# A change to a kernel

A Trainium2 kernel in raw Bass. Each change is traced through the code before it is run; then its result is given, and at the end why.

## The inputs

From the reference program:

~~~python
kernel_name = 'mk_xattn_ffn_d4_seqx_r8_f45ad8'
~~~

The reference program's inputs, by name, type and shape:

~~~text
x: float32 [4, 256, 128]
ctx_1024: float32 [4, 256, 128]
_lenS2: int32 [4]
mask_BxS2_bf1: bool [4, 256]
mask_1x1xSxS2_if1: int32 [1, 1, 256, 256]
L0_xattn_W_q: float32 [128, 128]
L0_xattn_W_k: float32 [128, 128]
L0_xattn_W_v: float32 [128, 128]
L0_xattn_W_o: float32 [128, 128]
L0_ffn_shared_w1: float32 [512, 128]
L0_ffn_shared_b1: float32 [512]
L0_ffn_shared_w2: float32 [128, 512]
L0_ffn_shared_b2: float32 [128]
L0_ffn_router_w: float32 [8, 128]
L0_ffn_router_b: float32 [8]
L0_ffn_spec_w1: float32 [8, 512, 128]
L0_ffn_spec_b1: float32 [8, 512]
L0_ffn_spec_w2: float32 [8, 128, 512]
L0_ffn_spec_b2: float32 [8, 128]
L1_xattn_wq: float32 [128, 128, 8]
L1_xattn_wk: float32 [128, 128, 8]
L1_xattn_wv: float32 [128, 128, 8]
L1_xattn_bu: float32 [128, 8]
L1_xattn_bv: float32 [128, 8]
L1_xattn_wo: float32 [128, 8, 128]
L1_xattn_pos_w: float32 [128, 128]
L1_ffn_g1: float32 [128]
L1_ffn_be1: float32 [128]
L1_ffn_mix_w: float32 [128, 128]
L1_ffn_mix_b: float32 [128]
L1_ffn_g2: float32 [128]
L1_ffn_be2: float32 [128]
L1_ffn_router_w: float32 [128, 8]
L1_ffn_w1: float32 [8, 128, 512]
L1_ffn_b1: float32 [8, 512]
L1_ffn_w2: float32 [8, 512, 128]
L1_ffn_b2: float32 [8, 128]
L2_xattn_w_q: float32 [128, 128]
L2_xattn_w_k: float32 [128, 128]
L2_xattn_w_v: float32 [128, 128]
L2_xattn_w_o: float32 [128, 128]
L2_ffn_Wr: float32 [128, 8]
L2_ffn_W1: float32 [8, 128, 512]
L2_ffn_W2: float32 [8, 512, 128]
L3_xattn_Wq: float32 [128, 128]
L3_xattn_bq: float32 [128]
L3_xattn_Wk: float32 [128, 128]
L3_xattn_bk: float32 [128]
L3_xattn_Wv: float32 [128, 128]
L3_xattn_bv: float32 [128]
L3_xattn_Wo: float32 [128, 128]
L3_xattn_bo: float32 [128]
L3_ffn_wr: float32 [128, 8]
L3_ffn_br: float32 [8]
L3_ffn_w1: float32 [8, 128, 512]
L3_ffn_b1: float32 [8, 512]
L3_ffn_w2: float32 [8, 512, 128]
L3_ffn_b2: float32 [8, 128]
~~~

## The kernel

This version passes the check below. Parts that the changes do not touch are left out, as marked.

~~~python
import concourse.bass as bass
from concourse import mybir
from contextlib import ExitStack
B, S, D = 4, 256, 128
TOK = B * S
NT = TOK // 128
F, E = 512, 8
FC = F // 128
H1 = 8
BH1 = B * H1
POS = 128
WIN = 2 * S - 1
# ... lines 13 to 15 left out
L1_NEG = -3.0e38
NARROW = {"a0": (8, 16, 0.25), "a2": (16, 8, float(8 ** -0.5)), "a3": (16, 8, 1.0)}
LAYER_OF = {"a0": 0, "a2": 1, "a3": 2}
PAIRS = ((0, 0), (0, 1), (1, 0), (1, 1), (0, 2), (2, 0))
# ... lines 20 to 25 stand in the diff
    ALU, ACT, AX = mybir.AluOpType, mybir.ActivationFunctionType, mybir.AxisListType
    ctx = ExitStack()
    with ctx:
        def sb(name, shape, dt=fp32):
            return ctx.enter_context(nc.sbuf_tensor(name, shape, dt))
        made = {}
        def sem(name):
            if name not in made:
                made[name] = ctx.enter_context(nc.semaphore(name.replace(".", "_")))
            return made[name]
# ... lines 36 to 39 left out
        narrow = {k: B * h for k, (h, _, _) in NARROW.items()}
        COUNTS = {n: [("a0", c("a0")), ("a2", c("a2")), ("a3", c("a3"))] for n, c in {
            **dict.fromkeys(("k", "kt", "v", "va", "q", "qt", "qp"), lambda k: 2), "kp": lambda k: 1,
            **dict.fromkeys(("S", "nm", "e", "T", "pv"), lambda k: narrow[k]),
# ... lines 44 to 51 stand in the diff
        inner = lambda keys: [f"{k}.{hf}" for hf in range(2) for k in keys]
        norms = halves(("a0", "f0", "a1")) + inner(("f1", "f1b", "f1c")) + halves(("a2", "f2", "a3", "f3"))
        COUNTS |= {"mv": [(k, 1) for k in norms], "rstd": [(k, 1) for k in norms], "xn": [(k, 4) for k in norms]}
        turns = halves(("ctx", "a0", "f0", "a1")) + inner(("f1", "f1n")) + halves(("a2", "f2", "a3", "f3"))
        COUNTS |= {n: [(k, 1) for k in turns] for n in ("tr", "nT")}
        COUNTS["x"] = [("a0", B), ("a1", NT), ("a2", B), ("a3", B)]
        def at(key, name, v):
            base = 0
            for k, total in COUNTS[name]:
                if k == key:
                    assert 0 < v <= total, (key, name, v)
                    return sem(name), base + v
                base += total
            raise KeyError(key)
# ... lines 66 to 73 left out
        xn = place("xn", 0, [128, NT, D])
        xm = sb("xm", [128, NT, D])
        nT = [place("nT0", 4096, [128, TOK]), sb("nT1", [128, TOK])]
        cx = sb("cx", [128, NT, D])
        cT = sb("cT", [128, TOK])
        W = sb("W", [128, 9, 2 * F])
        aw = sb("aw", [128, 12, D])
        big = sb("big", [128, 18432])
        late = sb("late", [128, 8192])
        P = [place(f"P{i}", 8192 + 2048 * i, [128, 2, S]) for i in range(2)]
        PTs = [place(f"PTs{i}", 12288 + 2048 * i, [128, 2, S]) for i in range(2)]
        ident = sb("ident", [128, 128])
        identb = sb("identb", [128, 128], bf16)
        lowert = sb("lowert", [128, E, E])
        half = sb("half", [128, NT])
        stats = sb("stats", [128, NT, 6])
        mv = sb("mv", [128, NT, 2])
        rstd = sb("rstd", [128, NT])
# ... lines 92 to 109 left out
        b1 = sb("b1", [128, 3, 9 * FC])
        b2 = sb("b2", [9, 3, D])
        mixw = sb("mixw", [128, D])
        lg = sb("lg", [128, NT, E])
        sel = sb("sel", [128, NT, E])
        ex = sb("ex", [128, NT, E])
        tmax = sb("tmax", [128, NT])
        tsum = sb("tsum", [128, NT])
        comb = sb("comb", [128, NT, 9])
# ... lines 119 to 140 left out
        WQ = xm
        QF = late[:, 7168:8192].rearrange("p (s t) -> p s t", s=2)
        PWf = QT
# ... lines 144 to 149 stand in the diff
        bank = [ctx.enter_context(nc.psum_tensor(f"bank{i}", [128, 512], fp32)) for i in range(8)]
        M = [6, 7]
        PVB = [4, 5, M[1]]
        def bank_of(name, usual):
            return 7 if name in ("f1.0", "f1n.0") else M[usual]
# ... lines 155 to 161 stand in the diff
        def bias_step(key, hf):
            return 5 if (key, hf) == ("f1", 0) else 3
        AFTER = dict(zip(ORDER, ORDER[1:]))
        SLOTLOAD = {"f0": 1, "f1": 2, "f2": 3, "f3": 4}
        def x_ready(eng, key, hf=1):
            n = len(ORDER) if key == "out" else ORDER.index(key)
            if n == 0:
                eng.wait_ge(sem("ld.x"), 16)
            elif ORDER[n - 1] in FFN:
                eng.wait_ge(*at(ORDER[n - 1], "acc", (hf + 1) * FFN[ORDER[n - 1]][0]))
            elif ORDER[n - 1] == "a1":
                eng.wait_ge(*at("a1", "x", B + 2 * (hf + 1)))
            else:
                eng.wait_ge(*at(ORDER[n - 1], "x", 2 * (hf + 1)))
        @block.sync
        def _(sp):
            sp.dma_start(cx[:, :, :], A["ctx"].rearrange("(t p) d -> p t d", p=128)).then_inc(sem("ld.ctx"), 16)
            sp.dma_start(aw[:, 0:4, :], A["aw"][0:4].rearrange("w i o -> i w o")).then_inc(sem("ld.aw"), 16)
            sp.dma_start(x[:, :, :], A["x"].rearrange("(t p) d -> p t d", p=128)).then_inc(sem("ld.x"), 16)
            sp.dma_start(leni[:, :], bass.AP(A["lens"].tensor, 0, [[0, 128], [1, B]])).then_inc(sem("ld.lens"), 16)
            def expert(key, e):
# ... lines 183 to 188 stand in the diff
            small = [(m2i[:, :, :], A["mask2"].rearrange("(t p) k -> p t k", p=128)),
                     (m1u[:, :], A["mask1"]),
                     (qkb[:, :], A["qkb"]),
                     (rows[:, :, :], bass.AP(A["rows"].tensor, 0, [[0, 128], [D, 7], [1, D]])),
                     (rb[:, :, :], bass.AP(A["rb"].tensor, 0, [[0, 128], [E, 2], [1, E]])),
# ... lines 194 to 201 stand in the diff
                sp.dma_start(dst, src).then_inc(sem("ld.small"), 16)
            sp.dma_start(aw[:, 4:12, :], A["aw"][4:12].rearrange("w i o -> i w o")).then_inc(sem("ld.aw2"), 16)
            def stack(key, side, half=None):
                H, d, _ = NARROW[key]
                n = LAYER_OF[key]
                cols = slice(0, TOK) if half is None else slice(512 * half, 512 * (half + 1))
                dst = (Qs, Ks)[side]
                if side:
                    sp.wait_ge(*at(key, "kp", 1))
                    if key == "a3":
                        sp.wait_ge(*at("a2", "S", narrow["a2"]))
# ... lines 213 to 219 left out
                src = scratch[side].rearrange("(h i) c t -> i h c t", i=d)
# ... lines 221 to 225 left out
            sp.dma_start(Ks[MASK_ROW:MASK_ROW + 1, 1:8, :], Ks[MASK_ROW:MASK_ROW + 1, 0:1, :].broadcast_to([1, 7, TOK]))\
              .then_inc(sem("ld.mask"), 16)
# ... lines 228 to 231 left out
            sp.wait_ge(*at("a0", "pv", narrow["a0"]))
            sp.wait_ge(sem("c.masks"), 1)
            for i, n in enumerate(("wqT", "wkT", "wvT", "wo")):
                sp.dma_start(wide[:, i], A[f"a1.{n}"]).then_inc(sem("ld.wide"), 16)
            sp.dma_start(WQ[:, :, :], A["a1.wq"]).then_inc(sem("ld.wide"), 16)
            sp.wait_ge(*at("f0", "comb", 2))
# ... lines 238 to 243 stand in the diff
                    if e == 4:
# ... lines 245 to 253 stand in the diff
            def link(ins):
                chain[0] += 1
                ins.then_inc(sem("pool.chain"), 1)
                pool.wait_ge(sem("pool.chain"), chain[0])
            link(pool.memset(ident[:, :], 0.0))
            link(pool.affine_select(out=ident[:, :], in_=ident[:, :], compare_op=ALU.not_equal, fill=1.0, base=0,
                                    pattern=[[-1, 128]], channel_multiplier=1))
            pool.tensor_copy(identb[:, :], ident[:, :]).then_inc(sem("c.ident"), 1)
            pool.wait_ge(sem("c.ident"), 1)
# ... lines 263 to 266 left out
            link(pool.iota(qpos[:, :].rearrange("p (b t) -> p b t", t=2), pattern=[[0, B], [128, 2]], base=0,
                           channel_multiplier=1, allow_small_or_imprecise_dtypes=True))
            link(pool.memset(lowert[:, :, :], 1.0))
            pool.affine_select(out=lowert[:, :, :], in_=lowert[:, :, :], compare_op=ALU.is_gt, fill=0.0, base=0,
# ... lines 271 to 276 stand in the diff
                pool.wait_ge(*at(name, "mv", 1))
# ... lines 278 to 283 stand in the diff
                    pool.memset(Qs[96:128, 0:8, :], 1.0).then_inc(sem("c.rows"), 1)
                    pool.wait_ge(sem("c.rows"), 1)
                if name == "f1c.1":
                    pool.wait_ge(sem("a1.o"), 2 * BH1)
# ... lines 288 to 293 stand in the diff
            v = nc.vector
            def link(ins):
                chain[0] += 1
                ins.then_inc(sem("dve.chain"), 1)
                dve.wait_ge(sem("dve.chain"), chain[0])
            def norm_stats(key, hf, src):
                n = norms.index(f"{key}.{hf}")
                if n:
                    dve.wait_ge(*at(norms[n - 1], "xn", 4))
                for t in range(4 * hf, 4 * hf + 4):
                    ins = v.bn_stats(stats[:, t, :], src[:, t, :])
                link(ins)
                for t in range(4 * hf, 4 * hf + 4):
                    ins = v.bn_aggr(mv[:, t, :], stats[:, t, :])
                ins.then_inc(sem("mv"), 1)
# ... lines 309 to 315 stand in the diff
                dve.wait_ge(*at(key, "qt", hf + 1))
                split(QT, slice(512 * hf, 512 * (hf + 1)), "qp")
            def row(i, n=NT):
                return rows[:, i:i + 1, :].broadcast_to([128, n, D])
            def mask_row():
                dve.wait_ge(sem("ld.lens"), 16)
# ... lines 322 to 351 left out
            def values(key):
                H, d, _ = NARROW[key]
# ... lines 354 to 366 left out
            def attention(key):
# ... lines 368 to 386 left out
                def normalise(g):
                    b, j = g // G, g % G
                    src = bank[PVB[g % 3]][:, 256:512].rearrange("p (t h w) -> p t h w", t=2, w=32)
# ... lines 390 to 410 left out
                for i in range(n + 17):
                    if i < n:
                        dve.wait_ge(*at(key, "S", i + 1))
                        v.tensor_reduce(negmax[:, i % 4, :], bank[i % 2][:, :].rearrange("p (t k) -> p t k", t=2),
                                        AX.X, ALU.max, negate=True).then_inc(sem("nm"), 1)
# ... lines 416 to 421 left out
                    if i == 1:
                        x_ready(dve, key, 1)
                        norm_stats(key, 1, x)
                    if i == 3:
# ... lines 426 to 442 stand in the diff
                link(v.tensor_copy(nH[:, cols], nT[1][:, cols]))
                v.tensor_tensor(nL[:, cols], nT[1][:, cols], nH[:, cols].bitcast(fp32), ALU.subtract).then_inc(sem("np"), 1)
            def split_weights(key, u):
                e = u % FFN[key][0]
                if u >= 2:
                    dve.wait_ge(*at(key, "up", FC * (u - 1)))
                elif key == "f1":
                    dve.wait_ge(sem("a1.o"), 2 * BH1)
                else:
                    before = ORDER[ORDER.index(key) - 1]
                    dve.wait_ge(*at(before, "pv", narrow[before]))
                dve.wait_ge(sem(f"w.slot{e}"), 32 * SLOTLOAD[key] if e < 8 else 32)
                link(v.tensor_copy(wH[u % 2][:, :], W[:, e, 0:F]))
                v.tensor_tensor(wL[u % 2][:, :], W[:, e, 0:F], wH[u % 2][:, :].bitcast(fp32), ALU.subtract).then_inc(sem("wp"), 1)
            def router(key, hf):
                nE, keep = FFN[key]
                ts = slice(4 * hf, 4 * hf + 4)
                n = [4, E]
                lgh, exh, selh, combh = lg[:, ts, :], ex[:, ts, :], sel[:, ts, :], comb[:, ts, 0:E]
                tmaxh, tsumh = tmax[:, ts], tsum[:, ts]
                ca, cb = cmp_a[:, ts], cmp_b[:, ts]
                dve.wait_ge(*at(key, "lg", hf + 1))
                src = bank[bank_of(f"{key}.{hf}", 0)][:, 0:4 * E].rearrange("p (t e) -> p t e", e=E)
                if key in ("f0", "f3"):
                    r = int(key == "f3")
                    v.tensor_tensor(lgh, src, rb[:, r:r + 1, :].broadcast_to([128, 4, E]), ALU.add).then_inc(sem("lgc"), 1)
                else:
                    v.tensor_copy(lgh, src).then_inc(sem("lgc"), 1)
                dve.wait_ge(*at(key, "lgc", hf + 1))
                if keep == 2:
                    link(v.tensor_reduce(tmaxh, lgh, AX.X, ALU.max))
                    v.tensor_tensor(exh, lgh, tmaxh.unsqueeze(2).broadcast_to([128, 4, E]), ALU.subtract).then_inc(sem("d"), 1)
                other = lgh.unsqueeze(2).broadcast_to([128, 4, E, E])
                own = lgh.unsqueeze(3).broadcast_to([128, 4, E, E])
                v.tensor_tensor(ca, other, own, ALU.is_gt)
                link(v.tensor_tensor(cb, other, own, ALU.is_equal))
                link(v.tensor_tensor(cb, cb, lowert[:, :, :].unsqueeze(1).broadcast_to([128, 4, E, E]), ALU.mult))
# ... lines 480 to 486 stand in the diff
                if key == "f1":
                    link(v.tensor_reduce(tsumh, exh, AX.X, ALU.add))
                link(v.tensor_tensor(selh, selh, exh, ALU.mult))
                if key != "f1":
# ... lines 491 to 496 stand in the diff
                res = big[:, 10240:10240 + WIN]
                link(v.tensor_copy(PW[0][:, 0:WIN], pw))
                link(v.tensor_tensor(res, pw, PW[0][:, 0:WIN], ALU.subtract))
                link(v.tensor_copy(PW[1][:, 0:WIN], res))
                v.tensor_tensor(PW[2][:, 0:WIN], res, PW[1][:, 0:WIN], ALU.subtract).then_inc(sem("a1.pw"), 1)
            def ffn(key):
                nE, keep = FFN[key]
# ... lines 504 to 533 left out
                    ins.then_inc(sem("acc"), 1)
# ... lines 535 to 612 left out
            def inner_layer(hf, stage):
                ts = slice(4 * hf, 4 * hf + 4)
# ... lines 615 to 636 left out
                elif stage == 4:
                    norm_apply("f1c", hf, xm, xn)
                    dve.wait_ge(*at(f"f1c.{hf}", "xn", 4))
                    link(v.tensor_tensor(xn[:, ts, :], xn[:, ts, :], row(3, 4), ALU.mult))
                    v.tensor_tensor(xn[:, ts, :], xn[:, ts, :], row(4, 4), ALU.add).then_inc(sem("f1.n2"), 1)
            for key in ORDER:
                if key in NARROW:
# ... lines 644 to 651 stand in the diff
            def load_table(key, func):
                i = ORDER.index(key)
                act.wait_ge(sem("c.rest"), 1)
                a.activation(warm[:, i:i + 1], half[:, 0:1], func)
            def copy_T(key, hf, dst):
                act.wait_ge(*at(f"{key}.{hf}", "tr", 1))
                a.activation(dst[:, 512 * hf:512 * (hf + 1)], bank[bank_of(f"{key}.{hf}", hf if key == "ctx" else 0)][:, :], ACT.Copy).then_inc(sem("nT"), 1)
# ... lines 659 to 666 left out
                ins.then_inc(sem("qt"), 1)
            def router(key, hf):
                if FFN[key][1] == 2:
# ... lines 670 to 675 stand in the diff
                for c in range(2):
                    act.wait_ge(*at(key, "k", c + 1))
                    kt = KT[:, 512 * c:512 * (c + 1)]
# ... lines 679 to 683 left out
            def attention(key):
                H, d, scale = NARROW[key]
# ... lines 686 to 690 left out
                ffn_key = AFTER[key]
                load_table(key, ACT.Exp)
                for i in range(n + 17):
                    if i < n:
# ... lines 695 to 697 left out
                        for t in range(2):
                            ins = a.activation(P[i % 2][:, t, :], bank[i % 2][:, 256 * t:256 * (t + 1)], ACT.Exp,
                                               bias=negmax[:, i % 4, t:t + 1])
# ... lines 701 to 707 left out
                    if i >= 8 and (i - 8) % 4 == 0 and (i - 8) // 4 < n // 4:
# ... lines 709 to 712 left out
                        a.activation(Os[g % 2][:, :], bank[PVB[g % 3]][:, 0:256], ACT.Copy).then_inc(sem("oe"), 1)
                    if i >= H + 10 and (i - H - 10) % H == 0 and (i - H - 10) // H < B:
# ... lines 715 to 718 left out
                        a.activation(attT[b % 2][:, :], bank[6][:, 0:256], ACT.Copy).then_inc(sem("ate"), 1)
                    if i == 6:
                        copy_T(key, 1, nT[0])
                    if i == 8:
# ... lines 723 to 728 stand in the diff
                    dst = (AQK, CVO)[i // 2][:, 4 * (i % 2):4 * (i % 2) + 4, :]
                    ins = a.activation(dst, bank[M[i % 2]][:, :].rearrange("p (h m) -> p h m", h=4), ACT.Copy)
                else:
                    ins = a.activation(bst[:, 0, :], bank[M[0]][:, 0:H1], ACT.Copy, scale=float(D) ** -0.5)
                ins.then_inc(sem("a1.w"), 1)
            def ffn(key, nTk):
                nE, keep = FFN[key]
                bi = {"f0": 0, "f1": 1, "f3": 2}.get(key)
                func = {"f0": ACT.Gelu_apprx_tanh, "f1": ACT.Silu, "f2": ACT.Relu, "f3": ACT.Gelu}[key]
                act.wait_ge(sem("ld.small"), SMALL)
                load_table(key, func)
                nxt = AFTER.get(key)
                for u in range(2 * nE):
                    hf, e = divmod(u, nE)
                    for c in range(FC):
                        act.wait_ge(*at(key, "up", FC * u + c + 1))
                        if c == 0 and u >= 2:
                            act.wait_ge(*at(key, "down", u - 1))
                        dst = hid[u % 2][:, c, :]
                        if bi is None:
                            ins = a.activation(dst, bank[c][:, :], func)
                        else:
                            ins = a.activation(dst, bank[c][:, :], func, bias=b1[:, bi, FC * e + c:FC * e + c + 1])
                        ins.then_inc(sem("h"), 1)
                    if u == 0:
                        router(key, 0)
                    if key == "f1":
                        if u == 3:
                            copy_T("f1", 1, nT[0])
                        if u == 6:
                            copy_T("f1n", 1, nT[1])
                    elif u == 2:
                        copy_T(key, 1, nT[1])
                    if u == (7 if key == "f1" else 3):
                        router(key, 1)
                    if e == bias_step(key, hf) + 1 and key != "f2":
                        act.wait_ge(*at(key, "cT", hf + 1))
                        a.activation(combT[0:nE, 512 * hf:512 * (hf + 1)], bank[M[1]][0:nE, :], ACT.Copy)\
                            .then_inc(sem("cTe"), 1)
                    if key == "f0" and 6 <= u < 11:
                        wide_weights(u - 6)
                    if u == KV_STEP.get(key, 99) + 1:
                        project(NEXT[key])
                    if u == nE + 3 and nxt:
                        copy_T(nxt, 0, nT[0])
                    if u == nE + 4 and nxt in NARROW:
                        queries(nxt, 0)
            def wide_attention():
# ... lines 777 to 780 left out
                for qh in range(2):
                    for m in range(2 * H1):
# ... lines 783 to 785 left out
                        if m < H1:
# ... lines 787 to 791 left out
                            a.activation(QF[:, k % 2, :], bank[4 + m % 4][:, :], ACT.Identity,
                                         bias=bst[:, 1, h:h + 1], scale=scale)
                            a.activation(Q1[0].rearrange("p q (b h) -> p b q h", h=H1)[:, :, :, h], src, ACT.Identity,
                                         bias=bst[:, 1, h:h + 1], scale=scale).then_inc(sem("a1.qf"), 1)
                        else:
                            a.activation(T1.rearrange("p q (b h) -> p b q h", h=H1)[:, :, :, h], src, ACT.Identity,
                                         bias=bst[:, 0, h:h + 1], scale=scale).then_inc(sem("a1.te"), 1)
# ... lines 799 to 810 left out
                    for j in range(33):
# ... lines 812 to 820 left out
                        if j >= 1:
# ... lines 822 to 825 left out
                            a.activation(PTs[k % 2][:, 0, :], bank[2 + k % 2][:, 0:256], ACT.Copy).then_inc(sem("a1.pte"), 1)
                        if qh and j == 27:
                            copy_T("f1", 0, nT[0])
            for key in ORDER:
                if key in NARROW:
# ... lines 831 to 840 stand in the diff
            reader = {}
            def take(k):
                if k in reader:
                    pe.wait_ge(*reader.pop(k))
                return bank[k]
            def turn(key, hf, src, ready):
                k = bank_of(f"{key}.{hf}", hf if key == "ctx" else 0)
                dst = take(k)
# ... lines 849 to 859 stand in the diff
                mm(dst[:, :], aw[:, 4 * LAYER_OF[key], :], nT[0][:, 512 * hf:512 * (hf + 1)], start=True, stop=True).then_inc(sem("q"), 1)
                reader[M[1 - hf]] = at(key, "qt", hf + 1)
            def logits(key, hf):
                nTk = nT[1]
                pe.wait_ge(sem("ld.small"), SMALL)
                pe.wait_ge(*at(f"{'f1n' if key == 'f1' else key}.{hf}", "nT", 1))
                k = bank_of(f"{key}.{hf}", 0)
                dst = take(k)
                for i in range(4):
                    t = 4 * hf + i
                    ins = mm(dst[:, E * i:E * (i + 1)], nTk[:, 128 * t:128 * (t + 1)], rw[:, int(key[1]), :], start=True, stop=True)
                ins.then_inc(sem("lg"), 1)
                reader[k] = at(key, "lgc", hf + 1)
# ... lines 873 to 892 left out
            def up(key, u):
# ... lines 894 to 903 left out
                    ins.then_inc(sem("up"), 1)
                    reader[c] = at(key, "h", FC * u + c + 1)
            def attention(key):
# ... lines 907 to 935 left out
                    ins.then_inc(sem("S"), 1)
# ... lines 937 to 943 left out
                    ins.then_inc(sem("T"), 1)
# ... lines 945 to 976 left out
                for i in range(n + 17):
# ... lines 978 to 987 left out
                    if i >= H + 11 and (i - H - 11) % H == 0 and (i - H - 11) // H < B:
                        out_project((i - H - 11) // H)
                    if i == 6:
# ... lines 991 to 1002 stand in the diff
                if i < 4:
                    l, r = ((WQT, WKT), (WVT, WO))[i // 2]
                    for j in range(4):
# ... lines 1006 to 1010 left out
                ins.then_inc(sem("a1.pre"), 1)
                reader[M[i % 2]] = (sem("a1.w"), i + 1)
            def ffn(key, nTk):
                nE, keep = FFN[key]
                nxt = AFTER.get(key)
                def down(u):
# ... lines 1017 to 1025 left out
                    ins.then_inc(sem("down"), 1)
# ... lines 1027 to 1040 left out
                    ins.then_inc(sem("b2"), 1)
# ... lines 1042 to 1071 left out
                    turn("f1", hf, xm, lambda t: (sem("f1.n"), hf + 1))
# ... lines 1073 to 1168 left out
                            inner_layer(0, (26, 29, 33).index(j))
            for key in ORDER:
                if key in NARROW:
# ... lines 1172 to 1181 stand in the diff
    from concourse.bass_utils import run_bass_kernel_spmd
    g = {k: np.asarray(v) for k, v in inputs.items()}
    T = lambda a, *p: np.ascontiguousarray(np.transpose(a, p or None))
    row = np.arange(WIN) - (S - 1) + POS // 2
    row = np.clip(np.where(row < 0, row + POS, row), 0, POS - 1)
    cols = lambda a: np.ascontiguousarray(a.reshape(-1, 128).T)
# ... lines 1188 to 1190 left out
    a = {
# ... lines 1192 to 1205 left out
        "f0.w1": np.concatenate([T(g["L0_ffn_spec_w1"], 0, 2, 1), T(g["L0_ffn_shared_w1"])[None]]),
        "f0.w2": np.concatenate([T(g["L0_ffn_spec_w2"], 0, 2, 1), T(g["L0_ffn_shared_w2"])[None]]),
        "f0.b1": cols(np.concatenate([g["L0_ffn_spec_b1"], g["L0_ffn_shared_b1"][None]])),
# ... lines 1209 to 1215 stand in the diff
    for name, v in a.items():
        dram = "in_" + name.replace(".", "_")
        arrays[dram] = np.ascontiguousarray(v)
# ... lines 1219 to 1223 left out
~~~

## The check

Each version is built for the chip and then run in the instruction-level simulator with its race detector on. The run must end, and the outputs must be finite and agree with the reference within bounds. A version can fail by a data race, a semaphore race, a deadlock, NaN or inf, wrong values, a read of memory that it has not written, or a refusal by the build. The simulator fills memory that was never written with NaN and refuses most reads of bytes that still belong to an earlier tile.

## Change 1, to the kernel above

~~~diff
--- before.py
+++ after.py
@@ -20,6 +20,14 @@
 MASK_ROW = 96
 ROWS = {"a0": 128, "a2": 96, "a3": 96}
 FFN = {"f0": (9, 2), "f1": (8, 2), "f2": (8, 2), "f3": (8, 1)}
+DENSE = ("f0", "f1", "f2")
+CAP = TOK
+MORE = TOK // 128 - 1
+BLOCKS = E + MORE
+ROWW = 2 * D + 1
+GROUPS = E + 1
+WEXT = FC + D
+NOWHERE = 1 << 20
 def build(nc, A, out):
     fp32, bf16, i32, u8 = mybir.dt.float32, mybir.dt.bfloat16, mybir.dt.int32, mybir.dt.uint8
     fp32r = mybir.dt.float32r
@@ -44,8 +52,9 @@
             "pte": lambda k: narrow[k] - act_evacuations(narrow[k]), "pta": lambda k: act_evacuations(narrow[k]),
             **dict.fromkeys(("oe", "ot", "att"), lambda k: narrow[k] // 4),
             **dict.fromkeys(("attT", "ate", "out"), lambda k: B)}.items()}
-        COUNTS |= {n: [(k, c(k)) for k in ("f0", "f1", "f2", "f3")] for n, c in {
-            **dict.fromkeys(("lg", "lgc", "comb"), lambda k: 2), **dict.fromkeys(("d", "ex"), lambda k: 2 * int(FFN[k][1] == 2)),
+        COUNTS |= {n: [(k, 2) for k in FFN] for n in ("lg", "lgc")}
+        COUNTS |= {n: [(k, c(k)) for k in DENSE] for n, c in {
+            "comb": lambda k: 2, **dict.fromkeys(("d", "ex"), lambda k: 2 * int(FFN[k][1] == 2)),
             **dict.fromkeys(("up", "h"), lambda k: 2 * FC * FFN[k][0]), **dict.fromkeys(("down", "acc", "wp"), lambda k: 2 * FFN[k][0]), "np": lambda k: 2,
             **dict.fromkeys(("cT", "cTe", "b2", "b2a"), lambda k: 0 if k == "f2" else 2)}.items()}
         halves = lambda keys: [f"{k}.{hf}" for k in keys for hf in range(2)]
@@ -144,6 +153,30 @@
         PW = [KT[:, 256 * i:256 * (i + 1)].bitcast(bf16) for i in range(3)]
         QR = [Os[i][:, :] for i in range(2)]
         GT = [att[i][:, 0, :] for i in range(2)]
+        zrow = sb("zrow", [128, ROWW])
+        idx = sb("idx", [128, NT], i32)
+        oneh = sb("oneh", [128, NT, E], bf16)
+        send = late[:, 4608:4608 + NT * ROWW].rearrange("p (t c) -> p t c", c=ROWW)
+        hidB = [late[:, 6664 + 512 * i:7176 + 512 * i].rearrange("p (c t) -> p c t", c=FC) for i in range(2)]
+        xmw = xm[:, :, :].rearrange("p t d -> p (t d)")
+        before, every = (xmw[:, 64 * i:64 * (i + 1)].bitcast(bf16) for i in range(2))
+        fullw = xmw[:, 128:184].rearrange("p (e m) -> p e m", e=E)
+        startw = xmw[:, 184:248].rearrange("p (j e) -> p j e", e=E)
+        ebase = xmw[:, 248:256]
+        jrow, jblk, jexp = (xmw[:, 256 + 64 * i:256 + 64 * i + MORE * GROUPS].rearrange("p (j e) -> p j e", e=GROUPS) for i in range(3))
+        slot = xmw[:, 448:480].rearrange("p (t e) -> p t e", e=E)
+        w56 = xmw[:, 480:536].rearrange("p (e m) -> p e m", e=E)
+        more, first = (xmw[:, 544 + 16 * i:544 + 16 * i + GROUPS] for i in range(2))
+        last9 = xmw[:, 576:585]
+        pre = xmw[:, 592:664].rearrange("p (e f) -> p e f", f=E)
+        inlo, inhi, rowv = (xmw[:, 672 + 64 * i:672 + 64 * i + MORE * GROUPS].rearrange("p (j e) -> p j e", e=GROUPS) for i in range(3))
+        plan = xmw[:, 864:864 + 2 * MORE].bitcast(i32)
+        got = [big[:, ROWW * j:ROWW * (j + 1)] for j in range(BLOCKS)]
+        wmore = [big[:, 3856 + 1156 * j:3856 + 1156 * (j + 1)] for j in range(MORE)]
+        wext = big[:, 11948:11948 + E * WEXT].rearrange("p (e c) -> p e c", c=WEXT)
+        xgT = [big[:, 13004 + 128 * i:13132 + 128 * i] for i in range(2)]
+        yB = [big[:, 13260 + 128 * i:13388 + 128 * i] for i in range(3)]
+        sent = nc.dram_tensor("rows_scratch", [(E + 1) * CAP, ROWW], fp32, kind="Internal").ap()
         nL, nH = (place(n, 4096 * i, [128, TOK], fp32r) for i, n in enumerate(("nL", "nH")))
         wH, wL = ([place(f"{n}{i}", o + 2048 * i, [128, F], fp32r) for i in range(2)] for n, o in (("wH", 8192), ("wL", 12288)))
         scratch = nc.dram_tensor("parts_scratch", [2, 128, 3, TOK], bf16, kind="Internal").ap()
@@ -155,7 +188,7 @@
         def out_bank(qh, b):
             return 6 if qh else 6 + b % 2
         block = ctx.enter_context(nc.Block())
-        SMALL = 16 * 15
+        SMALL = 16 * 13
         ORDER = ["a0", "f0", "a1", "f1", "a2", "f2", "a3", "f3"]
         NEXT = {"f1": "a2", "f2": "a3"}
         KV_STEP = {"f1": 8, "f2": 5}
@@ -183,6 +216,9 @@
                 prev = {"f1": "f0", "f2": "f1", "f3": "f2"}.get(key)
                 if prev and e < FFN[prev][0]:
                     sp.wait_ge(*at(prev, "down", FFN[prev][0] + e + 1))
+                if key == "f3":
+                    sp.dma_start(W[:, e, :], A["f3.wx"][e, :, 0:2 * F]).then_inc(sem(f"w.slot{e}"), 16)
+                    return
                 sp.dma_start(W[:, e, 0:F], A[f"{key}.w1"][e]).then_inc(sem(f"w.slot{e}"), 16)
                 sp.dma_start(W[:, e, F:2 * F].rearrange("p (c d) -> p c d", c=FC),
                              A[f"{key}.w2"][e].rearrange("(c p) d -> p c d", p=128)).then_inc(sem(f"w.slot{e}"), 16)
@@ -194,8 +230,7 @@
                      (rw[:, :, :], A["rw"].rearrange("l d e -> d l e")),
                      (b1[:, 0, :], A["f0.b1"]),
                      (b1[:, 1, 0:8 * FC], A["f1.b1"]),
-                     (b1[:, 2, 0:8 * FC], A["f3.b1"]),
-                     (b2[:, 0, :], A["f0.b2"]), (b2[0:8, 1, :], A["f1.b2"]), (b2[0:8, 2, :], A["f3.b2"]),
+                     (b2[:, 0, :], A["f0.b2"]), (b2[0:8, 1, :], A["f1.b2"]),
                      (mixw[:, :], A["mixw"]),
                      (bub[:, 0, :], A["bu"]), (bub[:, 1, :], A["bv"])]
             for dst, src in small:
@@ -238,6 +273,9 @@
             sp.dma_start(PWf[:, 0:WIN], A["a1.pos"]).then_inc(sem("ld.pos"), 16)
             for e in range(8):
                 expert("f1", e)
+            sp.wait_ge(sem("c.zrow"), 1)
+            sp.dma_start(sent.rearrange("(p r) c -> p r c", p=128),
+                         zrow[:, :].unsqueeze(1).broadcast_to([128, (E + 1) * CAP // 128, ROWW])).then_inc(sem("ld.zrow"), 16)
             for key, nxt in (("a2", "f2"), ("a3", "f3")):
                 stack(key, 1)
                 for e in range(8):
@@ -245,9 +283,21 @@
                         stack(key, 0, 0)
                     expert(nxt, e)
                 stack(key, 0, 1)
-            x_ready(sp, "out")
-            sp.dma_start(out.rearrange("(t p) d -> p t d", p=128), x[:, :, :]).then_inc(sem("stored"), 16)
-            sp.wait_ge(sem("stored"), 16)
+            sp.wait_ge(*at("a3", "S", narrow["a3"]))
+            sp.dma_start(wext[:, :, :], A["f3.wx"][:, :, 2 * F:].rearrange("e p c -> p e c")).then_inc(sem("f3.wext"), 16)
+            sp.wait_ge(sem("f3.sent"), 16 * NT)
+            for e in range(E):
+                sp.dma_start(got[e], sent[CAP * e:CAP * e + 128, :]).then_inc(sem(f"f3.got{e}"), 16)
+            sp.wait_ge(sem("f3.plan"), 1)
+            for j in range(MORE):
+                r0 = sp.value_load(plan[0:1, j:j + 1], min_val=0, max_val=GROUPS * CAP - 128)
+                sp.dma_start(got[E + j], sent[bass.ds(r0, 128), :]).then_inc(sem(f"f3.got{E + j}"), 16)
+            for j in range(MORE):
+                e0 = sp.value_load(plan[0:1, MORE + j:MORE + j + 1], min_val=0, max_val=E - 1)
+                sp.dma_start(wmore[j], A["f3.wx"].rearrange("e p c -> p e c")[:, bass.ds(e0, 1), :].rearrange("p e c -> p (e c)"))\
+                  .then_inc(sem(f"f3.w{j}"), 16)
+            for i in range(3):
+                sp.wait_ge(sem(f"stored{i}"), 16 * len(range(i, BLOCKS, 3)))
         @block.gpsimd
         def _(pool):
             chain = [0]
@@ -271,6 +321,9 @@
                                pattern=[[1, E], [-1, E]], channel_multiplier=0).then_inc(sem("c.rest"), 1)
             pool.wait_ge(sem("c.rest"), 1)
             link(pool.memset(comb[:, :, :], 1.0))
+            link(pool.memset(zrow[:, 0:2 * D], 0.0))
+            pool.memset(zrow[:, 2 * D:ROWW].bitcast(i32), NOWHERE).then_inc(sem("c.zrow"), 1)
+            pool.wait_ge(sem("c.zrow"), 1)
             pool.memset(Va[:, :, :, :], 0.0).then_inc(sem("c.Va"), 1)
             def layer_norm_rstd(name):
                 ts = slice(4 * int(name[-1]), 4 * int(name[-1]) + 4)
@@ -278,6 +331,31 @@
                 link(pool.tensor_scalar(rstd[:, ts], mv[:, ts, 1], LN_EPS, None, ALU.add))
                 pool.tensor_tensor(rstd[:, ts], rstd[:, ts], half[:, ts], ALU.pow).then_inc(sem("rstd"), 1)
                 pool.wait_ge(*at(name, "rstd", 1))
+            def route_tables():
+                pool.wait_ge(*at("f2", "down", 16))
+                pool.wait_ge(*at("f1", "acc", 16))
+                pool.iota(send[:, :, 2 * D:ROWW].bitcast(i32), pattern=[[128, NT], [0, 1]], base=0, channel_multiplier=1)\
+                    .then_inc(sem("f3.ids"), 1)
+                link(pool.memset(every, 1.0))
+                link(pool.memset(before, 1.0))
+                link(pool.affine_select(out=before, in_=before, compare_op=ALU.is_gt, fill=0.0, base=0,
+                                        pattern=[[1, 128]], channel_multiplier=-1))
+                flat = dict(base=0, channel_multiplier=0, allow_small_or_imprecise_dtypes=True)
+                link(pool.iota(fullw, pattern=[[0, E], [128, MORE]], **{**flat, "base": 128}))
+                link(pool.iota(ebase, pattern=[[CAP, E]], **flat))
+                link(pool.iota(jrow, pattern=[[128, MORE], [CAP, GROUPS]], **{**flat, "base": 128}))
+                link(pool.iota(jblk, pattern=[[1, MORE], [0, GROUPS]], **flat))
+                link(pool.iota(jexp, pattern=[[0, MORE], [1, GROUPS]], **flat))
+                link(pool.memset(jexp[:, :, E:GROUPS], 0.0))
+                pool.memset(more[:, E:GROUPS], 99.0).then_inc(sem("f3.tables"), 1)
+            def send_rows(hf):
+                pool.wait_ge(sem("f3.idx"), hf + 1)
+                pool.wait_ge(sem("f3.xc"), hf + 1)
+                pool.wait_ge(sem("f3.ids"), 1)
+                pool.wait_ge(sem("ld.zrow"), 16)
+                for t in range(4 * hf, 4 * hf + 4):
+                    pool.indirect_dma_start(sent, bass.IndirectOffsetOnAxis(idx[:, t:t + 1], 0), send[:, t, :], None)\
+                        .then_inc(sem("f3.sent"), 16)
             for name in norms:
                 layer_norm_rstd(name)
                 if name == "a0.0":
@@ -288,6 +366,14 @@
                     link(pool.memset(Va[:, :, :, :], 0.0))
                     pool.memset(big[:, 0:16384], 0.0).then_inc(sem("c.zero"), 1)
                     pool.wait_ge(sem("c.zero"), 1)
+                if name == "a3.1":
+                    route_tables()
+                if name in ("f3.0", "f3.1"):
+                    send_rows(int(name[-1]))
+            for j in range(BLOCKS):
+                pool.wait_ge(sem("f3.y"), j + 1)
+                pool.indirect_dma_start(out, bass.IndirectOffsetOnAxis(got[j][:, 2 * D:ROWW].bitcast(i32), 0), yB[j % 3], None,
+                                        bounds_check=TOK - 1, oob_is_err=False).then_inc(sem(f"stored{j % 3}"), 16)
         @block.vector
         def _(dve):
             chain = [0]
@@ -309,7 +395,7 @@
             def norm_apply(key, hf, src, dst):
                 dve.wait_ge(*at(f"{key}.{hf}", "rstd", 1))
                 for t in range(4 * hf, 4 * hf + 4):
-                    v.tensor_scalar(dst[:, t, :], src[:, t, :], mv[:, t, 0:1], rstd[:, t:t + 1],
+                    v.tensor_scalar(dst[:, t, 0:D], src[:, t, :], mv[:, t, 0:1], rstd[:, t:t + 1],
                                     ALU.subtract, ALU.mult).then_inc(sem("xn"), 1)
             def query_parts(key, hf):
                 dve.wait_ge(sem("st.w"), 16 * (3 * LAYER_OF[key] + 1))
@@ -426,17 +512,19 @@
                         norm_apply(key, 1, x, xn)
                     if i == 9:
                         query_parts(key, 1)
-                    if i in (n + 6, n + 8):
+                    if i in (n + 6, n + 8) and ffn_key in DENSE:
                         split_weights(ffn_key, (i - n - 6) // 2)
                     if i == 2 * H + 13:
                         x_ready(dve, ffn_key, 0)
                         norm_stats(ffn_key, 0, x)
                     if i == 2 * H + 14:
-                        norm_apply(ffn_key, 0, x, xn)
-                    if i == 2 * H + 18:
+                        norm_apply(ffn_key, 0, x, xn if ffn_key in DENSE else send)
+                    if i == 2 * H + 18 and ffn_key in DENSE:
                         split_input(ffn_key, 0)
-                    if i == n + 16:
+                    if i == (n + 16 if ffn_key in DENSE else 2 * H + 20):
                         router(ffn_key, 0)
+                    if i == 2 * H + 23 and ffn_key not in DENSE:
+                        rows_of(0)
             def split_input(key, hf):
                 cols = slice(512 * hf, 512 * (hf + 1))
                 dve.wait_ge(*at(f"{'f1n' if key == 'f1' else key}.{hf}", "nT", 1))
@@ -480,7 +568,7 @@
                 link(v.tensor_tensor(ca, ca, cb, ALU.add))
                 link(v.tensor_reduce(selh, ca, AX.X, ALU.add))
                 if keep == 1:
-                    v.tensor_scalar(combh, selh, float(keep), None, ALU.is_lt).then_inc(sem("comb"), 1)
+                    v.tensor_scalar(oneh[:, ts, :], selh, float(keep), None, ALU.is_lt).then_inc(sem("f3.sel"), 1)
                     return
                 link(v.tensor_scalar(selh, selh, float(keep), None, ALU.is_lt))
                 dve.wait_ge(*at(key, "ex", hf + 1))
@@ -491,6 +579,57 @@
                     link(v.tensor_reduce(tsumh, selh, AX.X, ALU.add))
                 link(v.reciprocal(tsumh, tsumh))
                 v.tensor_tensor(combh, selh, tsumh.unsqueeze(2).broadcast_to([128, 4, E]), ALU.mult).then_inc(sem("comb"), 1)
+            def rows_of(hf):
+                ts = slice(4 * hf, 4 * hf + 4)
+                dve.wait_ge(sem("f3.cum"), hf + 1)
+                dve.wait_ge(sem("f3.tables"), 1)
+                link(v.tensor_tensor(slot, bank[M[0]][:, 0:4 * E].rearrange("p (t e) -> p t e", e=E),
+                                     ebase.unsqueeze(1).broadcast_to([128, 4, E]), ALU.add))
+                link(v.tensor_tensor(slot, slot, oneh[:, ts, :], ALU.mult))
+                with nc.allow_low_precision(reason="whole numbers below 2^24"):
+                    v.tensor_reduce(idx[:, ts], slot, AX.X, ALU.add).then_inc(sem("f3.idx"), 1)
+            def plan_blocks():
+                n = bank[M[0]][:, 64:64 + E]
+                grid = [128, MORE, GROUPS]
+                link(v.tensor_tensor(w56, n.unsqueeze(2).broadcast_to([128, E, MORE]), fullw, ALU.is_gt))
+                link(v.tensor_reduce(more[:, 0:E], w56, AX.X, ALU.add))
+                link(v.tensor_tensor(pre[:, 0:E, :], more[:, 0:E].unsqueeze(1).broadcast_to([128, E, E]), lowert[:, :, :], ALU.mult))
+                link(v.tensor_copy(pre[:, E, :], more[:, 0:E]))
+                link(v.tensor_reduce(first, pre, AX.X, ALU.add))
+                link(v.tensor_tensor(last9, first, more, ALU.add))
+                link(v.tensor_tensor(inlo, first.unsqueeze(1).broadcast_to(grid), jblk, ALU.is_le))
+                link(v.tensor_tensor(inhi, last9.unsqueeze(1).broadcast_to(grid), jblk, ALU.is_le))
+                link(v.tensor_tensor(inlo, inlo, inhi, ALU.subtract))
+                link(v.scalar_tensor_tensor(rowv, first.unsqueeze(1).broadcast_to(grid), -128.0, jrow, ALU.mult, ALU.add))
+                link(v.tensor_tensor(rowv, rowv, inlo, ALU.mult))
+                link(v.tensor_tensor(inhi, inlo, jexp, ALU.mult))
+                with nc.allow_low_precision(reason="whole numbers below 2^24"):
+                    link(v.tensor_reduce(plan[:, 0:MORE], rowv, AX.X, ALU.add))
+                    v.tensor_reduce(plan[:, MORE:2 * MORE], inhi, AX.X, ALU.add).then_inc(sem("f3.plan"), 1)
+            def routed():
+                x_ready(dve, "f3", 1)
+                norm_stats("f3", 1, x)
+                norm_apply("f3", 1, x, send)
+                router("f3", 1)
+                rows_of(1)
+                plan_blocks()
+                def turned(j):
+                    dve.wait_ge(sem("f3.T"), j + 1)
+                    if j >= 2:
+                        dve.wait_ge(sem("f3.up"), j - 1)
+                    v.tensor_copy(xgT[j % 2], bank[j % 2][:, 0:128]).then_inc(sem("f3.xT"), 1)
+                def finished(j):
+                    dve.wait_ge(sem("f3.down"), j + 1)
+                    if j >= 3:
+                        dve.wait_ge(sem(f"stored{j % 3}"), 16 * (j // 3))
+                    b2r = wext[:, j, FC:] if j < E else wmore[j - E][:, 2 * F + FC:]
+                    link(v.tensor_tensor(yB[j % 3], bank[4 + j % 2][:, 0:128], b2r, ALU.add))
+                    v.tensor_tensor(yB[j % 3], yB[j % 3], got[j][:, D:2 * D], ALU.add).then_inc(sem("f3.y"), 1)
+                for j in range(BLOCKS + 2):
+                    if j < BLOCKS:
+                        turned(j)
+                    if j >= 2:
+                        finished(j - 2)
             def position_windows():
                 dve.wait_ge(sem("ld.pos"), 16)
                 pw = PWf[:, 0:WIN]
@@ -644,8 +783,10 @@
                     attention(key)
                 elif key == "a1":
                     wide_attention()
+                elif key in DENSE:
+                    ffn(key)
                 else:
-                    ffn(key)
+                    routed()
         @block.scalar
         def _(act):
             a = nc.scalar
@@ -670,6 +811,25 @@
                     act.wait_ge(*at(key, "d", hf + 1))
                     exh = ex[:, 4 * hf:4 * hf + 4, :]
                     a.activation(exh, exh, ACT.Exp).then_inc(sem("ex"), 1)
+            def keep_x(hf):
+                x_ready(act, "f3", hf)
+                act.wait_ge(*at("f2", "down", 16))
+                ts = slice(4 * hf, 4 * hf + 4)
+                a.activation(send[:, ts, D:2 * D], x[:, ts, :], ACT.Copy).then_inc(sem("f3.xc"), 1)
+            def routed():
+                act.wait_ge(sem("ld.small"), SMALL)
+                load_table("f3", ACT.Gelu)
+                keep_x(1)
+                copy_T("f3", 1, nT[1])
+                act.wait_ge(sem("f3.wext"), 16)
+                for j in range(BLOCKS):
+                    b1r = wext[:, j, 0:FC] if j < E else wmore[j - E][:, 2 * F:2 * F + FC]
+                    act.wait_ge(sem("f3.up"), j + 1)
+                    if j >= 2:
+                        act.wait_ge(sem("f3.down"), j - 1)
+                    for c in range(FC):
+                        ins = a.activation(hidB[j % 2][:, c, :], bank[2 + j % 2][:, 128 * c:128 * (c + 1)], ACT.Gelu, bias=b1r[:, c:c + 1])
+                    ins.then_inc(sem("f3.h"), 1)
             copy_T("ctx", 0, cT)
             copy_T("ctx", 1, cT)
             def project(key):
@@ -723,6 +883,8 @@
                         queries(key, 1)
                     if i == 2 * H + 17:
                         copy_T(ffn_key, 0, nT[1])
+                        if ffn_key not in DENSE:
+                            keep_x(0)
             def wide_weights(i):
                 act.wait_ge(sem("a1.pre"), i + 1)
                 if i < 4:
@@ -831,10 +993,12 @@
                     attention(key)
                 elif key == "a1":
                     wide_attention()
-                else:
+                elif key in DENSE:
                     if key == "f1":
                         copy_T("f1n", 0, nT[1])
                     ffn(key, nT[1])
+                else:
+                    routed()
         @block.tensor
         def _(pe):
             mm, tr = nc.tensor.matmul, nc.tensor.transpose
@@ -849,11 +1013,11 @@
                 for i in range(4):
                     t = 4 * hf + i
                     pe.wait_ge(*ready(t))
-                    ins = tr(dst[:, 128 * i:128 * (i + 1)], src[:, t, :], ident[:, :])
+                    ins = tr(dst[:, 128 * i:128 * (i + 1)], src[:, t, 0:D], ident[:, :])
                 ins.then_inc(sem("tr"), 1)
                 reader[k] = at(f"{key}.{hf}", "nT", 1)
             def turn_norm(key, hf):
-                turn(key, hf, xn, lambda t: at(f"{key}.{hf}", "xn", t - 4 * hf + 1))
+                turn(key, hf, send if key == "f3" else xn, lambda t: at(f"{key}.{hf}", "xn", t - 4 * hf + 1))
             def queries(key, hf):
                 pe.wait_ge(*at(f"{key}.{hf}", "nT", 1))
                 dst = take(M[1 - hf])
@@ -991,12 +1155,65 @@
                         turn_norm(key, 1)
                     if i == 8:
                         queries(key, 1)
-                    if i == n + 9:
+                    if i == n + 9 and ffn_key in DENSE:
                         up(ffn_key, 0)
                     if i == 2 * H + 16:
                         turn_norm(ffn_key, 0)
-                    if i == n + 16:
+                    if i == (n + 16 if ffn_key in DENSE else 2 * H + 19):
                         logits(ffn_key, 0)
+                    if i == 2 * H + 22 and ffn_key not in DENSE:
+                        ranks(0)
+            def ranks(hf):
+                pe.wait_ge(sem("f3.sel"), hf + 1)
+                pe.wait_ge(sem("f3.tables"), 1)
+                dst = take(M[0])
+                cum = dst[:, 0:4 * E].rearrange("p (t e) -> p t e", e=E)
+                ins = mm(dst[:, 0:4 * E], before, oneh[:, 4 * hf:4 * hf + 4, :], start=True, stop=False, skip_group_check=True)
+                for t in range(4 * hf + 3):
+                    to = max(t + 1 - 4 * hf, 0)
+                    ins = mm(cum[:, to:4, :], every, oneh[:, t:t + 1, :].broadcast_to([128, 4 - to, E]), start=False,
+                             stop=t == 4 * hf + 2, skip_group_check=True)
+                if hf:
+                    for t in range(NT):
+                        ins = mm(dst[:, 64:64 + E], every, oneh[:, t, :], start=t == 0, stop=t == NT - 1, skip_group_check=True)
+                ins.then_inc(sem("f3.cum"), 1)
+                reader[M[0]] = (sem("f3.idx"), hf + 1) if hf == 0 else (sem("f3.plan"), 1)
+            def routed():
+                turn_norm("f3", 1)
+                logits("f3", 1)
+                ranks(1)
+                def turned(j):
+                    pe.wait_ge(sem(f"f3.got{j}"), 16)
+                    dst = take(j % 2)
+                    tr(dst[:, 0:128], got[j][:, 0:D], ident[:, :]).then_inc(sem("f3.T"), 1)
+                    reader[j % 2] = (sem("f3.xT"), j + 1)
+                def up_block(j):
+                    pe.wait_ge(sem("f3.xT"), j + 1)
+                    if j < E:
+                        pe.wait_ge(sem(f"w.slot{j}"), 32 * 3 + 16)
+                    else:
+                        pe.wait_ge(sem(f"f3.w{j - E}"), 16)
+                    w1 = W[:, j, 0:F] if j < E else wmore[j - E][:, 0:F]
+                    dst = take(2 + j % 2)
+                    for c in range(FC):
+                        ins = mm(dst[:, 128 * c:128 * (c + 1)], w1[:, 128 * c:128 * (c + 1)], xgT[j % 2], start=True, stop=True)
+                    ins.then_inc(sem("f3.up"), 1)
+                    reader[2 + j % 2] = (sem("f3.h"), j + 1)
+                def down_block(j):
+                    pe.wait_ge(sem("f3.h"), j + 1)
+                    w2 = W[:, j, F:2 * F] if j < E else wmore[j - E][:, F:2 * F]
+                    dst = take(4 + j % 2)
+                    for c in range(FC):
+                        ins = mm(dst[:, 0:128], hidB[j % 2][:, c, :], w2[:, 128 * c:128 * (c + 1)], start=c == 0, stop=c == FC - 1)
+                    ins.then_inc(sem("f3.down"), 1)
+                    reader[4 + j % 2] = (sem("f3.y"), j + 1)
+                for j in range(BLOCKS + 2):
+                    if j < BLOCKS:
+                        turned(j)
+                    if 1 <= j <= BLOCKS:
+                        up_block(j - 1)
+                    if j >= 2:
+                        down_block(j - 2)
             def wide_weights(i):
                 pe.wait_ge(sem("ld.wide"), 16 * 5)
                 dst = take(M[i % 2])
@@ -1172,10 +1389,12 @@
                     attention(key)
                 elif key == "a1":
                     wide_attention()
-                else:
+                elif key in DENSE:
                     if key == "f1":
                         logits(key, 0)
                     ffn(key, nT[1])
+                else:
+                    routed()
 def kernel(**inputs):
     import numpy as np
     import concourse.bacc as bacc
@@ -1209,7 +1428,9 @@
         "f0.b2": np.concatenate([g["L0_ffn_spec_b2"], g["L0_ffn_shared_b2"][None]]),
         "f1.w1": g["L1_ffn_w1"], "f1.w2": g["L1_ffn_w2"], "f1.b1": cols(g["L1_ffn_b1"]), "f1.b2": g["L1_ffn_b2"],
         "f2.w1": g["L2_ffn_W1"], "f2.w2": g["L2_ffn_W2"],
-        "f3.w1": g["L3_ffn_w1"], "f3.w2": g["L3_ffn_w2"], "f3.b1": cols(g["L3_ffn_b1"]), "f3.b2": g["L3_ffn_b2"],
+        "f3.wx": np.concatenate([g["L3_ffn_w1"], T(g["L3_ffn_w2"].reshape(E, FC, 128, D), 0, 2, 1, 3).reshape(E, 128, F),
+                                 T(g["L3_ffn_b1"].reshape(E, FC, 128), 0, 2, 1),
+                                 np.broadcast_to(g["L3_ffn_b2"][:, None, :], (E, 128, D))], axis=2),
     }
     nc = bacc.Bacc("TRN2", target_bir_lowering=False, num_devices=1)
     arrays, handles = {}, {}
~~~

### Trace

1. Hunks in order.
- Constants: `CAP`=1024, `MORE`=7, `BLOCKS`=15, `ROWW`=257, `GROUPS`=9, `WEXT`=132, `NOWHERE`=2^20.
- `COUNTS`: f3 leaves `up`, `h`, `down`, `acc`, `wp`, `np`, `comb`, `cT`; it keeps `lg`, `lgc`.
- Buffers: new `zrow`, `idx`, `oneh`; views of `late`, `xm`, `big`; DRAM `sent` of 9216 x 257.
- `SMALL` 15 to 13, two loads gone; expert f3 becomes one load.
- SP: zero fill, `wext`, `got`, register-addressed blocks and weights, final waits.
- Pool: `zrow`, tables, row scatter, output scatter.
- DVE: `send` as destination, `rows_of`, `plan_blocks`, `routed`.
- ACT: `keep_x`, `routed`. PE: `ranks` on bank 6, `routed` on banks 0 to 5.
- Host: `f3.wx`.

2. View bounds. `send` is late[4608:6664], as 8*257=2056; `hidB` ends at 7688 of 8192. In `big`, `got` ends at 3855, `wmore` runs 3856 to 11948 (7*1156), `wext` to 13004 (8*132), `xgT` to 13260, `yB` to 13644 of 18432. In `xmw` (1024 wide), 63-wide grids sit on 64 strides, `pre` is 72=9*8 and `plan` ends at 878. No two live views overlap. New storage is 1028+32+128 bytes per partition; the total cannot be formed because allocations are left out.

3. Semaphore constants. Two `small` entries were removed, b1 row 2 and b2 row 2, and `SMALL` drops by 2*16. Their only user was the f3 `ffn`, now not called. For W slots, f0, f1, f2 give 96, then one load gives 112; `up_block` waits `32 * 3 + 16` = 112. `at("f2", "down", 8 + e + 1)` still exists. No printed call asks `at` for an f3 entry that was dropped; `x_ready(sp, "out")`, which would have, is removed.

4. Do the new views hit live data? `route_tables` waits f2 `down` 16 and f1 `acc` 16 before touching `send` and xm. DVE writes `send` columns 0:128 after its own f2 accumulation; ACT's `keep_x` waits f2 `down` 16. SP waits all 64 a3 `S` counts before `wext`, and everything else in `big` follows SP's `f3.sent` wait. The aliases of `late` and `big` are in left-out lines, so these waits are what can be judged; they fit buffers last read by f2 and by the scores.

5. The a3 loop has H=16, n=64. PE: turn at i=48, logits 51, ranks 54. ACT: copy and `keep_x(0)` at 49. DVE: norm apply 46, router 52, `rows_of(0)` 55. Can this cycle? Logits need ACT's 49; the router needs 51; ranks needs `f3.sel` from 52 and `f3.tables`, posted after a3.1 (stats at i=1). Pool enters `send_rows(0)` after rstd f3.0 and waits for idx from DVE at 55; DVE needs Pool's f3.1 rstd only later, in `routed`. `keep_x(0)` needs a3 `x` 2, which `x_ready(dve, ffn_key, 0)` at i=45 already requires. No cycle.

6. Bank 6. `ranks(0)` sets `reader[6] = f3.idx 1`, and `ranks(1)` sets `f3.plan 1`. The attention transpose evacuated by ACT from bank 6 at i=58 falls after ranks(0); the PE line that takes the bank is left out. The earlier turn at i=48 already precedes such a transpose, evacuated at 58, so a taking line is needed for it too. DVE issues `rows_of(0)` at 55, so the wait is met.

7. Accumulation in `ranks`. The first matmul starts all 32 columns; the later ones add. hf=0: t=0,1,2 cover `to`=1,2,3. hf=1: t=0..3 give `to`=0, t=4,5,6 give 1,2,3. Then the count group starts at columns 64:72 in the same bank. Does that clear the ranks? The Trainium skill's PSUM page says `first_mm` clears bits over the bank, not data, and the rank group is already finished. The ranks stay readable.

8. Values. `before` keeps m-p>0, so it counts earlier tokens. Masking by `oneh` and summing gives 1024e+rank: unique, at most 8191, exact in fp32. `more` counts n>128+128m, that is ceil(n/128)-1; the sum over experts is at most 7. `first` uses `lowert` (f<e). For a used block, row = 128+128(j-first)+1024e. Unused blocks take group 8, whose `more` is 99: at j=6, first=0 the row is 8192+128+768 = 9088, equal to `max_val`; the slice ends at 9216. Its weight index is 0. Every block is in range.

9. Unwritten reads? `zrow` fills all 128*72 rows of `sent`, id column 2^20; Pool waits `ld.zrow` before scattering, SP waits `f3.sent` 128, the sum of eight DMAs. Padding rows hold zeros and stay finite, and `bounds_check=TOK - 1, oob_is_err=False` drops them. Ids are carried as raw 4-byte words; no engine computes on column 256.

10. Scatter overlap: four row scatters fly together into `sent`, and up to three into `out`, with no order between them. Is that a write race? Rows are unique per token, and each token is in exactly one block, so bytes are disjoint. The skill's DMA page asks for unique indices within one DMA, which holds for the indices within bounds. A checker charging each indirect write with the whole tensor would object; that is unseen behaviour, a residual risk only.

11. Pipeline of 15 blocks. Block 0: got0, transpose in bank 0, `f3.xT` 1, up in bank 2, h, down in bank 4, `f3.y` 1, scatter. Block 7: xgT[1] waits `f3.up` 6 (block 5 read); hidB[1] waits `f3.down` 6; yB[1] waits `stored1` 16*2, blocks 1 and 4. Block 14: weights wait `f3.w6`; yB[2] waits `stored2` 64, blocks 2, 5, 8, 11. PE at trip j issues turned(j), up(j-1), down(j-2); DVE turned(j) wants up of j-2, issued one trip earlier. No deadlock. SP's last waits are 16*5 for each of three semaphores, matching 15 scatters. Each stored semaphore has at most one scatter in flight, since the next needs `f3.y` behind that wait.

12. Transitive order. DVE reads `wext` and `wmore` biases after `f3.down`, which follows ACT's `f3.wext` wait and PE's `f3.w` wait. Pool reads ids in `got` after `f3.y`. `slot` in `rows_of(1)` is rewritten after cum 2, which follows PE's bank-6 chain through idx 1. `plan` is read by SP after `f3.plan`, and its first reduction is linked.

13. Operands. Pool touches no PSUM. Every DVE instruction with a PSUM input has one. Matmul pairs agree in dtype: bf16 with bf16, fp32 with fp32. The int32 reductions sit inside `allow_low_precision`. Merging the size-1 `e` with `c` after `bass.ds(e0, 1)` gives [128,1156], matching `wmore`. Host: 512+512+4+128=1156, w2 ordered by partition then chunk, as the old load placed it.

14. Result: keep==1 made `comb` a 0/1 mask, so y + b2 + kept x is the old sum, one expert per token through ties broken by `lowert`. Plain fp32 matmuls replace the split ones.

15. No fault found. The riskiest new access is SP's `got` load over `big` and `sent`; `sp.wait_ge(sem("f3.sent"), 16 * NT)`, after the a3 `S` wait, closes it. What remains is hidden aliases and the treatment of parallel indirect writes. The forecast is a pass.

Verdict before the run: it passes the check (chance of passing: 73 in 100).

### Result

The version passed the check. It also gave the right result on a Trainium2 chip.

## Why change 1 passed

A near version failed with a semaphore race:

~~~text
SemaphoreRace: DVE (I-4077) waits for semaphore $158 stored >= 16, which can be met by Pool (I-660) (incremented it to 16) and also by Pool (I-668) (incremented it to 48): on hardware the wait may pass after either.
~~~

From that version to this one:

~~~diff
--- before.py
+++ after.py
@@ -297,5 +297,6 @@
                 sp.dma_start(wmore[j], A["f3.wx"].rearrange("e p c -> p e c")[:, bass.ds(e0, 1), :].rearrange("p e c -> p (e c)"))\
                   .then_inc(sem(f"f3.w{j}"), 16)
-            sp.wait_ge(sem("stored"), 16 * BLOCKS)
+            for i in range(3):
+                sp.wait_ge(sem(f"stored{i}"), 16 * len(range(i, BLOCKS, 3)))
         @block.gpsimd
         def _(pool):
@@ -373,5 +374,5 @@
                 pool.wait_ge(sem("f3.y"), j + 1)
                 pool.indirect_dma_start(out, bass.IndirectOffsetOnAxis(got[j][:, 2 * D:ROWW].bitcast(i32), 0), yB[j % 3], None,
-                                        bounds_check=TOK - 1, oob_is_err=False).then_inc(sem("stored"), 16)
+                                        bounds_check=TOK - 1, oob_is_err=False).then_inc(sem(f"stored{j % 3}"), 16)
         @block.vector
         def _(dve):
@@ -621,5 +622,5 @@
                     dve.wait_ge(sem("f3.down"), j + 1)
                     if j >= 3:
-                        dve.wait_ge(sem("stored"), 16 * (j - 2))
+                        dve.wait_ge(sem(f"stored{j % 3}"), 16 * (j // 3))
                     b2r = wext[:, j, FC:] if j < E else wmore[j - E][:, 2 * F + FC:]
                     link(v.tensor_tensor(yB[j % 3], bank[4 + j % 2][:, 0:128], b2r, ALU.add))
~~~

The riskiest place is the reuse of the three output buffers: `finished(j)` overwrites `yB[j % 3]` while Pool's earlier scatters from `yB` may still be reading. `dve.wait_ge(sem(f"stored{j % 3}"), 16 * (j // 3))` keeps it right. At j=3 it waits `stored0` >= 16, which only scatter 0 can have raised: the next on that semaphore, scatter 3, needs `f3.y` 4, which DVE posts after this wait. At j=14 it waits `stored2` >= 64, from scatters 2, 5, 8 and 11. Each semaphore thus has at most one scatter in flight.

The near version put all 15 scatters on `stored` and waited `16 * (j - 2)`, so 16 at j=3, with scatters 0, 1 and 2 possibly in flight. That is the message's wait: I-660 brings the semaphore to 16, and I-668, likely scatter 2, to 48. Either could satisfy it, so block 0's buffer might be rewritten before its scatter finished. The Trainium skill's DMA page gives the rule, one semaphore per in-flight slot: engines post their increments independently, so another DMA's early ones can fill the count. SP's final waits ask for 16*5 on each semaphore, covering all scatters.

The trace in hindsight. Step 11 decided it: "Each stored semaphore has at most one scatter in flight" is the property the near version lacked, and its values recount (32 at block 7, 64 at block 14, 80 at the end). Step 15 named the `got` load as riskiest instead. Step 10 is false at "four row scatters fly together": `send_rows` never waits on `f3.sent`, so all eight may be outstanding. Their rows are still disjoint. Step 8's "ceil(n/128)-1" fails for an expert with no tokens, where `more` is 0 and not -1; the bound of 7 still holds. The pass settles step 10's doubt about whole-tensor charging by the checker, and the hidden aliases for this run. Steps 4 and 6 rested partly on left-out lines.

To carry over. When several indirect DMAs drain a ring of buffers, check that each slot has its own completion semaphore, and that the next DMA on it is issued only after the wait that frees the slot, or after the completions that this wait counts.
